# A change to a kernel

A Trainium2 kernel in Tile for eight cores. Each change is traced through the code before it is run; then its result is given, and at the end why.

## The inputs

From the reference program:

~~~python
kernel_name = 'mk_adj_ffn_d1_adj_r2_8a59fe'
~~~

The reference program's inputs, by name, type and shape, before any split over the cores:

~~~text
x: bfloat16 [8, 2048, 128]
adj: bfloat16 [2048, 2048]
L0_gnn_W: bfloat16 [128, 128]
L0_ffn_router_w: bfloat16 [8, 128]
L0_ffn_w1: bfloat16 [8, 128, 128]
L0_ffn_b1: bfloat16 [8, 128]
L0_ffn_w2: bfloat16 [8, 128, 128]
L0_ffn_b2: bfloat16 [8, 128]
~~~

## The kernel

This version passes the check below.

~~~python
import concourse.bass as bass
import concourse.tile as tile
from concourse import mybir
from concourse.libnrt import ArmIdentity, get_fabric
from concourse.masks import make_identity
BF = mybir.dt.bfloat16
F32 = mybir.dt.float32
ALU = mybir.AluOpType
ACT = mybir.ActivationFunctionType
PSUM = bass.MemoryType.PSUM
DRAM = bass.MemoryType.DRAM
ET = mybir.EngineType
E = 8
SHIFT = 0.125
ORDER = (
    "agg P 0 0 0;agg P 0 1 0;agg P 0 1 1;agg P 1 0 0;agg P 1 1 1;agg P 1 0 1;agg P 0 0 1;agg P 1 1 0;"
    "agg P 3 1 0;agg P 3 0 0;agg P 2 1 0;agg P 2 1 1;agg P 2 0 0;agg P 3 0 1;agg P 4 0 0;agg P 2 0 1;"
    "agg P 4 1 1;agg P 4 0 1;agg P 5 0 0;agg P 6 0 1;agg P 6 1 1;agg P 6 0 0;agg P 7 0 0;agg P 7 0 1;"
    "agg P 5 0 1;agg P 7 1 0;agg P 5 1 1;relu D 0 0;w G 5;agg P 4 1 0;relu D 0 1;agg P 3 1 1;agg P 7 1 1;"
    "add D 0;agg P 5 1 0;agg P 6 1 0;bn D 0 0;agg P 0 2 0;bn D 0 1;agg P 1 2 1;relu A 1 0;tpx P 0;relu A 1 1;"
    "ag D 0;agg P 2 2 1;w G 6;agg P 4 2 1;x1T A 0;add D 1;agg P 5 2 1;pow G 0;agg P 0 2 1;bn D 1 1;lg P 0;"
    "agg P 5 2 0;bn D 1 0;tpx P 1;w G 7;enter G;rt D 0;agg P 6 2 1;agg P 6 3 0;x1T A 1;tok G 0 2;agg P 3 2 0;"
    "agg P 1 2 0;ag D 1;agg P 2 2 0;agg P 4 2 0;df D 0;pow G 1;lg P 1;tok D 0 1;agg P 7 2 1;tanh A 0;"
    "agg P 3 2 1;cm D 0;tok D 0 0;ctp P 0;agg P 7 2 0;tok G 0 3;tp P 0 0;tok D 1 0;cT A 0;tp P 0 2;agg P 6 2 0;"
    "rt D 1;cw S 0;agg P 1 3 1;tp P 0 1;tok G 1 1;relu A 2 0;agg P 7 3 1;tp P 0 3;agg P 5 3 1;relu A 2 1;"
    "df D 1;agg P 2 3 1;xt G 0;add D 2;tp P 1 0;tanh A 1;agg P 3 3 0;tokT A 0;cm D 1;agg P 7 3 0;bn D 2 1;"
    "ctp P 1;tpx P 2;bn D 2 0;cb S 0 0;h P 0 0 0;cT A 1;h P 0 0;cw S 1;ag D 2;agg P 3 3 1;cb S 0 1;h P 0 1 0;"
    "gelu A 0 0;x1T D 2;pow G 2;h P 0 1;cb S 0 2;tok D 1 3;lg P 2;tok D 1 2;tp P 1 1;agg P 0 3 0;cb S 0 3;"
    "gelu A 0 1;agg P 0 3 1;h P 0 2 0;tok D 2 1;tok G 2 2;rt D 2;h P 0 2;agg P 1 3 0;cb S 1 0;agg P 4 3 1;"
    "gelu A 0 2;agg P 5 3 0;cmul D 0 0;cb S 1 2;df G 2;agg P 2 3 0;agg P 6 3 1;cmul D 0 1;tp P 1 2;agg P 4 3 0;"
    "tanh A 2;tp P 1 3;h P 0 3 0;cmul G 0 2;cm D 2;relu A 3 0;h P 0 3;ctp P 2;y P 0 0;relu A 3 1;cT D 2;"
    "tokT A 1;add D 3;cw S 2;y P 0 1;tok D 2 3;cb S 1 3;gelu A 0 3;bn D 3 1;tpx P 3;cb S 1 1;og D 0 0;"
    "h P 1 0 0;tok G 2 0;h P 1 0;bn D 3 0;x1T A 3;h P 1 1 0;h P 1 1;ag D 3;gelu A 1 0;snd G 0 0;tp P 2 3;"
    "lg P 3;cb S 2 3;tp P 2 2;cmul D 0 3;tp P 2 1;y P 0 2;pow G 3;cb S 2 2;gelu A 1 1;cb S 2 0;cmul D 1 0;"
    "h P 1 2 0;tp P 2 0;cb S 2 1;h P 1 2;tok G 3 1;rt D 3;y P 0 3;tokT A 2;h P 1 3 0;gelu A 1 2;h P 1 3;"
    "og D 0 1;df G 3;y P 1 0;st S 0 0;cmul D 1 1;gelu A 1 3;snd G 0 1;tok D 3 3;h P 2 0 0;cmul D 1 2;xt G 1;"
    "h P 2 0;y P 1 1;tanh A 3;gelu A 2 0;cm D 3;cmul D 1 3;ctp P 3;y P 1 2;tok G 3 0;tok D 3 2;y P 1 3;cT A 3;"
    "cmul D 2 0;xt G 2;cw S 3;tp P 3 0;h P 2 1 0;og D 1;h P 2 1;st S 0 1;tp P 3 3;h P 2 2 0;gelu A 2 1;h P 2 2;"
    "snd G 1;y P 2 0;xt G 3;gelu A 2 2;tp P 3 1;cmul D 2 1;h P 2 3 0;cb S 3 0;h P 2 3;cb S 3 3;tp P 3 2;"
    "y P 2 1;gelu A 2 3;cb S 3 1;tokT D 3;cmul D 2 2;cb S 3 2;h P 3 0 0;h P 3 0;og D 2 0;h P 3 1 0;h P 3 1;"
    "gelu A 3 0;cmul D 2 3;snd G 2 0;y P 2 2;gelu A 3 1;y P 2 3;cmul D 3 0;st S 1;h P 3 2 0;h P 3 2;og D 2 1;"
    "h P 3 3 0;snd G 2 1;h P 3 3;gelu A 3 2;cmul D 3 1;y P 3 0;st S 2 0;gelu A 3 3;y P 3 1;cmul D 3 2;og D 3 0;"
    "y P 3 2;cmul D 3 3;snd G 3 0;st S 2 1;y P 3 3;og D 3 1;snd G 3 1;st S 3 0;st S 3 1"
)
HALVED = (0, 2, 3)
def input_shard_spec():
    return {"x": (None, ("core_a", "core_b", "hbm"), None)}
def kernel(tc, ins, outs):
    nc = tc.nc
    x, adj = ins["x"], ins["adj"]
    W, rw = ins["L0_gnn_W"], ins["L0_ffn_router_w"]
    w1, b1, w2, b2 = (ins["L0_ffn_" + k] for k in ("w1", "b1", "w2", "b2"))
    out = outs[0]
    sync, act, dve, pool, pe = nc.sync, nc.scalar, nc.vector, nc.gpsimd, nc.tensor
    cms = [
        tc.tile_pool(name="sb", bufs=1),
        tc.tile_pool(name="ps", bufs=1, space=PSUM),
        tc.tile_pool(name="dr", bufs=1, space=DRAM),
        tc.manual_schedule(),
    ]
    sb, ps, dr, _ = [c.__enter__() for c in cms]
    pcount = [0]
    def bank(b, shape, dt=F32):
        pcount[0] += 1
        return ps.tile(shape, dt, name=f"pb{b}_{pcount[0]}", offset=2048 * b)
    hcount = [0]
    def hps():
        hcount[0] += 1
        return bank(4 + 2 * (hcount[0] % 2), [128, 1024])
    xs = sb.tile([128, 8, 2, 128], BF, name="xs")
    arow = sb.tile([128, 2, 2048], BF, name="arow", tag="cb", bufs=4)
    acol = [sb.tile([128, 2, 2, 256], BF, name=f"acol{i}", tag="ge", bufs=16) for i in range(4)]
    w1r = sb.tile([128, E, 128], BF, name="w1r", tag="gc", bufs=8)
    w2r = sb.tile([128, E, 128], BF, name="w2r", tag="gc", bufs=8)
    Wr = sb.tile([128, 128], BF, name="Wr")
    rwr = sb.tile([8, 128], BF, name="rwr")
    b1r = sb.tile([1, E * 128], BF, name="b1r")
    b2x = sb.tile([128, 4, 128], BF, name="b2x")
    junk = sb.tile([128, 512], BF, name="junk")
    dve.memset(junk[:], 0.0)
    xv = x.rearrange("b (p h) f -> p b (h f)", h=2)
    av = adj.rearrange("(rq i jh) n -> i rq jh n", i=4, jh=4)
    sync.dma_start(out=xs[:].rearrange("p b h f -> p b (h f)"), in_=xv)
    pid_a = act.partition_id()
    sync.dma_start(out=Wr[:], in_=W[:, :])
    pid_s = sync.partition_id()
    rv = adj[bass.ds(pid_a * 256, 256), :].rearrange("(p h) m -> p (h m)", h=2)
    act.dma_start(out=arow[:].rearrange("p h m -> p (h m)"), in_=rv)
    for i in range(4):
        eng, pid = ((act, pid_a), (sync, pid_s))[i % 2]
        eng.dma_start(
            out=acol[i][:].rearrange("p j h n -> p (j h) n"), in_=av[i, :, :, bass.ds(pid * 256, 256)]
        )
    sync.dma_start(out=rwr[:], in_=rw[:, :])
    sync.dma_start(out=b1r[:], in_=b1.rearrange("(o e) h -> o (e h)", o=1))
    sync.dma_start(out=w1r[:], in_=w1.rearrange("e d h -> d e h"))
    sync.dma_start(out=w2r[:], in_=w2.rearrange("e h d -> h e d"))
    ident = sb.tile([128, 128], BF, name="ident")
    make_identity(nc, ident[:])
    cen = sb.tile([128, 128], BF, name="cen")
    dve.tensor_scalar(cen[:], ident[:], 1.0 / 128, None, ALU.subtract)
    ones = sb.tile([128, 1], BF, name="ones")
    dve.memset(ones[:], 1.0)
    brow = sb.tile([1, 128], BF, name="brow")
    dve.memset(brow[:], 1.0 / (128 * SHIFT))
    mhalf = sb.tile([128, 4], F32, name="mhalf")
    dve.memset(mhalf[:], -0.5)
    epsc = sb.tile([128, 1], F32, name="epsc")
    dve.memset(epsc[:], 1e-5)
    shiftc = sb.tile([128, 1], F32, name="shiftc")
    dve.memset(shiftc[:], SHIFT)
    tiny = sb.tile([128, 1], F32, name="tiny")
    dve.memset(tiny[:], 1e-30)
    scr = sb.tile([128, 1], F32, name="scr")
    act.activation(scr[:], epsc[:], ACT.Sqrt)
    pool.memset(b2x[:], 0.0)
    cmp_ = [sb.tile([128, 128], BF, name=f"cm{g}") for g in range(4)]
    for c_ in cmp_:
        pool.memset(c_[:], 0.0)
    def warm(n, b):
        jp = bank(b, [128, 512])
        for _ in range(n):
            pe.matmul(jp[:], lhsT=junk[:, 0:128], rhs=junk[:], start=True, stop=True)
    warm(8, 7)
    wps = bank(0, [128, 128])
    xT = sb.tile([128, 16, 128], BF, name="xT")
    xtps = []
    for half in range(2):
        xtp = bank(1 + half, [128, 8, 128], BF)
        for i in range(8):
            t = half * 8 + i
            pe.transpose(xtp[:, i, :], xs[:, t // 2, t % 2, :], ident[:])
        xtps.append(xtp)
    pe.matmul(wps[:], lhsT=cen[:], rhs=Wr[:], start=True, stop=True)
    Wc = sb.tile([128, 128], BF, name="Wc")
    st1 = sb.tile([128, 16, 6], F32, name="st1")
    def stats(lo, hi):
        for t in range(lo, hi):
            dve.bn_stats(st1[:, t, :], xs[:, t // 2, t % 2, :])
    stats(0, 7)
    act.copy(xT[:, 0:8, :], xtps[0][:])
    dve.tensor_copy(xT[:, 8:16, :], xtps[1][:])
    act.copy(Wc[:], wps[:])
    stats(7, 16)
    hps_, hwr = [], {}
    for qd in range(4):
        hp = bank(3 + qd, [128, 2, 2, 128])
        for i in range(4):
            pe.matmul(hp[:, i // 2, i % 2, :], lhsT=xT[:, qd * 4 + i, :], rhs=Wc[:], start=True, stop=True)
        hps_.append(hp)
        if qd >= 2:
            hwr[qd] = sb.tile([128, 2, 2, 128], BF, name=f"hwr{qd}")
            act.copy(hwr[qd][:], hp[:])
    v1 = sb.tile([128, 16], F32, name="v1")
    v2 = sb.tile([128, 16], F32, name="v2")
    dve.tensor_tensor(v1[:], st1[:, :, 1], st1[:, :, 4], ALU.subtract)
    dve.tensor_tensor(v2[:], st1[:, :, 2], st1[:, :, 5], ALU.add)
    dve.scalar_tensor_tensor(v1[:], v1[:], 32.0, v1[:], ALU.mult, ALU.mult)
    dve.tensor_tensor(v1[:], v1[:], v2[:], ALU.add)
    rstd1 = sb.tile([128, 16], F32, name="rstd1")
    act.activation(rstd1[:], v1[:], ACT.Sqrt, scale=1.0 / 128, bias=epsc[:, 0:1])
    dve.reciprocal(rstd1[:], rstd1[:])
    hw = [sb.tile([128, 2, 4, 128], BF, name=f"hw{i}") for i in range(2)]
    def scale(qd):
        eng, src = (dve, hps_[qd]) if qd < 2 else (pool, hwr[qd])
        eng.tensor_tensor(
            hw[qd // 2][:, :, 2 * (qd % 2) : 2 * (qd % 2) + 2, :].rearrange("p h b o -> p b h o"),
            src[:],
            rstd1[:, 4 * qd : 4 * qd + 4].rearrange("p (b h) -> p b h", h=2).unsqueeze(3).to_broadcast([128, 2, 2, 128]),
            ALU.mult,
        )
    for qd in (0, 2, 3):
        scale(qd)
    S = [sb.tile([128, 2, 2, 128], BF, name=f"S{j}") for j in range(8)]
    avw = arow[:].rearrange("p h (rq j k) -> p h j k rq", j=8, k=2)
    sps = {}
    def s_row(j):
        sps[j] = bank((7, 0, 1, 2, 5, 6, 0, 1)[j], [128, 2, 2, 128])
        for k in range(2):
            for h in range(2):
                pe.matmul(sps[j][:, k, h, :], lhsT=avw[:, h, j, k], rhs=ident[:], start=(k == 0 and h == 0), stop=False)
    def s_col(j):
        for k in range(2):
            pe.matmul(
                sps[j][:, k], lhsT=ident[:], rhs=acol[j // 2][:, j % 2, k, :].rearrange("p (c h) -> p h c", h=2),
                start=False, stop=k == 1,
            )
        if j in (3, 5, 7):
            dve.tensor_scalar(S[j][:], sps[j][:], 0.0, None, ALU.max)
        else:
            act.activation(S[j][:], sps[j][:], ACT.Relu)
    dps = bank(7, [128, 2])
    def s_sum(j):
        for k in range(2):
            for h in range(2):
                pe.matmul(
                    dps[:, h : h + 1], lhsT=S[j][:, k, h, :], rhs=ones[:],
                    start=(j == 0 and k == 0 and h == 0), stop=(j == 7 and k == 1 and h == 1),
                )
    for f, js in (
        (s_row, (0, 1, 2, 3)), (s_col, (0, 1)), (s_row, (4, 5)), (s_col, (2, 3)), (s_col, (4, 5)), (s_row, (6, 7)),
        (s_col, (6, 7)), (scale, (1,)), (s_sum, (0, 1, 2, 3, 4, 5)), (lambda n: warm(n, 3), (1,)), (s_sum, (6, 7)),
    ):
        for j in js:
            f(j)
    sqd = sb.tile([128, 2], F32, name="sqd")
    act.activation(sqd[:], dps[:], ACT.Sqrt, bias=tiny[:, 0:1])
    dis = sb.tile([128, 2], F32, name="dis")
    dve.reciprocal(dis[:], sqd[:])
    z = [sb.tile([128, 2, 4, 128], BF, name=f"z{i}") for i in range(2)]
    diag = sb.tile([128, 2, 128], BF, name="diag")
    ndis = sb.tile([128, 2], F32, name="ndis")
    negd = sb.tile([128, 2], F32, name="negd")
    for i in range(2):
        for h in range(2):
            dve.tensor_scalar(z[i][:, h], hw[i][:, h], dis[:, h : h + 1], None, ALU.mult)
        if i == 0:
            dve.scalar_tensor_tensor(negd[:], sqd[:], -1.0, sqd[:], ALU.mult, ALU.mult)
            for h in range(2):
                dve.tensor_scalar(diag[:, h, :], ident[:], negd[:, h : h + 1], None, ALU.mult)
    dve.tensor_scalar(ndis[:], dis[:], -1.0, None, ALU.mult)
    every = [[sb.tile([128, 2, 4, 128], BF, name=f"every{i}_{j}") for j in range(8)] for i in range(2)]
    acm = tc.collective(replica_groups=[list(range(8))], shared_outs=[e[:] for ee in every for e in ee], sems=8)
    ag = acm.__enter__()
    SEMS = [[0], [1], [2, 3], [4, 5], [6, 7], [8, 9, 10], [11, 12, 13], [14, 15]]
    due = [0] * 8
    def trigger(i):
        s_ = next(k for k, v in enumerate(SEMS) if i in v)
        due[s_] += ag.remote_dma_broadcast_einops(
            every[i // 8][i % 8][:], z[i // 8][i % 8 :: 8], remote_sem=ag.sems[s_], repeat="R p h b o -> S (R p) h b o"
        )
    def arrive(s_):
        ag.wait_inc(ag.sems[s_], due[s_], acquire=[every[i // 8][i % 8][:] for i in SEMS[s_]])
    nxt = 0
    for i in range(16):
        trigger(i)
        while nxt < 5 and SEMS[nxt][-1] <= i - 4:
            arrive(nxt)
            nxt += 1
    for t in range(4):
        sync.dma_start(out=b2x[t:32:4, t, :], in_=b2[:, :])
    w1c = sb.tile([128, E, 128], BF, name="w1c")
    w1p = bank(2, [128, 1024])
    for i in range(2):
        pe.matmul(w1p[:, 512 * i : 512 * i + 512], lhsT=cen[:], rhs=w1r[:, 4 * i : 4 * i + 4, :], start=True, stop=False)
        pe.matmul(w1p[:, 512 * i : 512 * i + 512], lhsT=brow[:], rhs=b1r[:, 512 * i : 512 * i + 512], start=False, stop=True)
    act.copy(w1c[:].rearrange("p e h -> p (e h)"), w1p[:])
    warm(1, 6)
    rwp = bank(7, [128, 8], BF)
    pe.transpose(rwp[:, 0:8], rwr[:], ident[0:8, 0:8])
    rwt = sb.tile([128, E], BF, name="rwt")
    dve.tensor_copy(rwt[:], rwp[:, 0:8])
    w2s = sb.tile([128, E, 128], BF, name="w2s")
    dve.tensor_scalar(w2s[:], w2r[:], 0.5, None, ALU.mult)
    dve.tensor_scalar(b2x[:], b2x[:], 0.5, None, ALU.mult)
    act.activation(scr[:], epsc[:], ACT.Gelu)
    acc = [bank(g, [128, 2, 2, 128]) for g in range(4)]
    for g in range(4):
        for h in range(2):
            pe.matmul(
                acc[g][:, h], lhsT=diag[:, h, :], rhs=z[g // 2][:, h, 2 * (g % 2) : 2 * (g % 2) + 2, :],
                start=h == 0, stop=False,
            )
    rwp2 = bank(6, [128, 8])
    pe.matmul(rwp2[:, 0:8], lhsT=cen[:], rhs=rwt[:], start=True, stop=True)
    rwc = sb.tile([128, E], BF, name="rwc")
    dve.tensor_copy(rwc[:], rwp2[:, 0:8])
    rec = [sb.tile([128, 8, 512], BF, name=f"rec{g}") for g in range(4)]
    T = {}
    def new(key, shape, dt=BF, **kw):
        T[key] = sb.tile(shape, dt, name=key.replace(" ", "_"), **kw)
        return T[key]
    def flat(ap):
        return ap.rearrange("p a b c -> p (a b) c")
    left = [16] * 4
    def agg(en, j, g, k):
        left[g] -= 1
        for h in range(2):
            pe.matmul(
                acc[g][:, h], lhsT=S[j][:, k, h, :], rhs=every[g // 2][j][:, k, 2 * (g % 2) : 2 * (g % 2) + 2, :],
                start=False, stop=(left[g] == 0 and h == 1),
            )
    def relu(en, g, h):
        r = T[f"r{g}"] if f"r{g}" in T else new(f"r{g}", [128, 2, 2, 128], tag="r", bufs=2)
        if en is act:
            act.activation(r[:, h], acc[g][:, h], ACT.Relu, scale=ndis[:, h : h + 1])
        else:
            dve.tensor_scalar(r[:, h], acc[g][:, h], ndis[:, h : h + 1], 0.0, ALU.mult, ALU.max)
    def add(en, g):
        x1 = new(f"x1{g}", [128, 4, 128])
        en.tensor_tensor(
            x1[:].rearrange("p (b h) c -> p b h c", h=2), T[f"r{g}"][:].rearrange("p h b c -> p b h c"),
            xs[:, 2 * g : 2 * g + 2], ALU.add,
        )
    def bn(en, g, k):
        st = T[f"st{g}"] if f"st{g}" in T else new(f"st{g}", [128, 4, 6], F32)
        for t in (2 * k, 2 * k + 1):
            dve.bn_stats(st[:, t, :], T[f"x1{g}"][:, t, :])
    def ag_(en, g):
        mv = new(f"mv{g}", [128, 4, 2], F32)
        for t in range(4):
            dve.bn_aggr(mv[:, t, :], T[f"st{g}"][:, t, :])
        dve.tensor_scalar(new(f"ve{g}", [128, 4], F32)[:], mv[:, :, 1], 1e-5, None, ALU.add)
    def pow_(en, g):
        pool.tensor_tensor(new(f"rs{g}", [128, 4], F32)[:], T[f"ve{g}"][:], mhalf[:], ALU.pow)
    def tok(en, g, t):
        tk = T[f"tok{g}"] if f"tok{g}" in T else new(f"tok{g}", [128, 4, 128])
        en.tensor_scalar(
            tk[:, t, :], T[f"x1{g}"][:, t, :], T[f"mv{g}"][:, t, 0:1], T[f"rs{g}"][:, t : t + 1], ALU.subtract, ALU.mult
        )
    def tp(en, g, t):
        pe.transpose(T[f"tp{g}"][:, t, :], T[f"tok{g}"][:, t, :], ident[:])
    def tokT(en, g):
        o_ = new(f"tokT{g}", [128, 4, 128])
        if en is act:
            act.activation(o_[:], T[f"tp{g}"], ACT.Identity, bias=shiftc[:, 0:1])
        else:
            dve.tensor_scalar(o_[:], T[f"tp{g}"], SHIFT, None, ALU.add)
    def tpx(en, g):
        bk = T[f"bk{g}"] = bank(g, [128, 1024], BF)
        T[f"tp{g}"] = bk[:, 0:512].rearrange("p (t c) -> p t c", t=4)
        T[f"px{g}"] = bk[:, 512:1024].rearrange("p (t c) -> p t c", t=4)
        T[f"lp{g}"] = bk[:, 512:576].bitcast(F32).rearrange("p (t e) -> p t e", t=4)
        T[f"cp{g}"] = bk[:, 512:640]
        for t in range(4):
            pe.transpose(T[f"px{g}"][:, t, :], T[f"x1{g}"][:, t, :], ident[:])
    def x1T(en, g):
        o_ = new(f"x1T{g}", [128, 4, 128], tag="x1T", bufs=2)
        (act.copy if en is act else dve.tensor_copy)(o_[:], T[f"px{g}"])
    def lg(en, g):
        for t in range(4):
            pe.matmul(T[f"lp{g}"][:, t, :], lhsT=T[f"x1T{g}"][:, t, :], rhs=rwc[:], start=True, stop=True)
    def rt(en, g):
        l_ = new(f"lg{g}", [128, 4, E], F32)
        dve.tensor_tensor(l_[:], T[f"lp{g}"], T[f"rs{g}"][:].unsqueeze(2).to_broadcast([128, 4, E]), ALU.mult)
        mx = new(f"mx{g}", [128, 4, 8], F32)
        for t in range(4):
            dve.max(mx[:, t, :], l_[:, t, :])
        dve.tensor_tensor(new(f"mk{g}", [128, 4, E], F32)[:], l_[:], mx[:, :, 1:2].to_broadcast([128, 4, E]), ALU.is_ge)
    def df(en, g):
        sm, d_, mx, l_ = new(f"sm{g}", [128, 4], F32), new(f"df{g}", [128, 4, E], F32), T[f"mx{g}"], T[f"lg{g}"]
        en.tensor_tensor(sm[:], mx[:, :, 0], mx[:, :, 1], ALU.add)
        if en is dve:
            dve.scalar_tensor_tensor(d_[:], sm[:].unsqueeze(2).to_broadcast([128, 4, E]), -0.5, l_[:], ALU.mult, ALU.add)
        else:
            pool.tensor_scalar(sm[:], sm[:], 0.5, None, ALU.mult)
            pool.tensor_tensor(d_[:], l_[:], sm[:].unsqueeze(2).to_broadcast([128, 4, E]), ALU.subtract)
    def tanh(en, g):
        act.activation(T[f"df{g}"][:], T[f"df{g}"][:], ACT.Tanh)
    def cm(en, g):
        d_, mk = T[f"df{g}"], T[f"mk{g}"]
        c_ = cmp_[g][:, 0:32].rearrange("p (e t) -> p t e", t=4)
        if en is dve:
            dve.scalar_tensor_tensor(c_, d_[:], 1.0, mk[:], ALU.add, ALU.mult)
        else:
            pool.tensor_scalar(d_[:], d_[:], 1.0, None, ALU.add)
            pool.tensor_tensor(c_, d_[:], mk[:], ALU.mult)
    def xt(en, g):
        pool.tensor_tensor(new(f"xt{g}", [128, 4, 128])[:], T[f"tok{g}"][:], T[f"x1{g}"][:], ALU.add)
    def ctp(en, g):
        pe.transpose(T[f"cp{g}"], cmp_[g][:], ident[:])
    def cT(en, g):
        o_ = new(f"cT{g}", [128, 128])
        (act.copy if en is act else dve.tensor_copy)(o_[:], T[f"cp{g}"])
    def cw(en, g):
        T[f"cd{g}"] = dr.tile([E, 512], BF, name=f"cd{g}")
        sync.dma_start(out=T[f"cd{g}"][:].rearrange("e (t p) -> (e t) p", t=4), in_=T[f"cT{g}"][0:32, :])
    def cb(en, g, e2):
        if f"cb{g}" not in T:
            new(f"cb{g}", [128, 4, 1024], tag="cb", bufs=4)
        n, k, lo, hi = (4, e2 % 2, 256 * (e2 // 2), 256 * (e2 // 2) + 256) if g in HALVED else (2, e2, 0, 512)
        sync.dma_start(
            out=T[f"cb{g}"][:, e2, :].rearrange("p (e t) -> p e t", e=n),
            in_=T[f"cd{g}"][n * k : n * k + n, lo:hi].unsqueeze(0).to_broadcast([128, n, hi - lo]),
        )
    def h_(en, g, e2, i=1):
        if i == 0:
            T[f"hp{g}{e2}"] = hps()
        if g in HALVED:
            for j in (2 * i, 2 * i + 1):
                pe.matmul(
                    T[f"hp{g}{e2}"][:, 256 * j : 256 * j + 256], lhsT=w1c[:, 4 * (e2 % 2) + j, :],
                    rhs=T[f"tokT{g}"][:, 2 * (e2 // 2) : 2 * (e2 // 2) + 2, :].rearrange("p t c -> p (t c)"),
                    start=j % 2 == 0, stop=j % 2 == 1,
                )
            return
        pe.matmul(
            T[f"hp{g}{e2}"][:, 512 * i : 512 * i + 512], lhsT=w1c[:, 2 * e2 + i, :],
            rhs=T[f"tokT{g}"][:].rearrange("p t c -> p (t c)"), start=True, stop=True,
        )
    def gelu(en, g, e2):
        ge = new(f"ge{g}{e2}", [128, 2, 512], tag="ge", bufs=16)
        act.activation(ge[:].rearrange("p a b -> p (a b)"), T[f"hp{g}{e2}"][:], ACT.Gelu)
    def cmul(en, g, e2):
        gc = new(f"gc{g}{e2}", [128, 1024], tag="gc", bufs=8)
        en.tensor_tensor(gc[:], T[f"ge{g}{e2}"][:].rearrange("p a b -> p (a b)"), T[f"cb{g}"][:, e2, :], ALU.mult)
    def y(en, g, e2):
        n, half, k = (4, e2 // 2, e2 % 2) if g in HALVED else (2, 0, e2)
        ts = range(2 * half, 2 * half + 2) if g in HALVED else range(4)
        yk = f"yp{g}{half}"
        if k == 0:
            if g < 3 and half:
                T[yk] = T[f"yp{g}"][:, 2:4, :]
            else:
                T[f"yp{g}"] = bank(0 if half else g, [128, 4, 128])
                T[yk] = T[f"yp{g}"][:, 0 : len(ts), :]
            for t in ts:
                pe.matmul(T[yk][:, t - ts[0], :], lhsT=T[f"cT{g}"][:], rhs=b2x[:, t, :], start=t == ts[0], stop=False)
        for t in ts:
            for i in range(n):
                c = 1024 // n * i + 128 * (t - ts[0])
                pe.matmul(
                    T[yk][:, t - ts[0], :], lhsT=T[f"gc{g}{e2}"][:, c : c + 128], rhs=w2s[:, n * k + i, :],
                    start=False, stop=(k == 8 // n - 1 and i == n - 1 and t == ts[-1]),
                )
    def og(en, g, half=None):
        lo, hi = (0, 4) if half is None else (2 * half, 2 * half + 2)
        dve.tensor_tensor(
            rec[g][:, 0, 128 * lo : 128 * hi].rearrange("p (t c) -> p t c", c=128), T[f"yp{g}{half or 0}"],
            T[f"xt{g}"][:, lo:hi, :], ALU.add,
        )
    def w(en, s_):
        arrive(s_)
        if s_ == 7:
            acm.__exit__(None, None, None)
    PA = {}
    for kk in range(128):
        a = ArmIdentity(kk, n=128)
        PA[a.logical] = a.pa
    shared = [r[:, 1:8, :] for r in rec]
    def mask(s, d):
        return get_fabric().get_dma_mask(s.rid, int(s.se_id), d.rid, int(d.se_id))
    cc = []
    o = out.rearrange("b (r p h) d -> b p r (h d)", r=8, h=2)
    def piece(g, t):
        return (g, 0, 512) if t is None else (g, 256 * t, 256 * t + 256)
    def enter(en):
        cc.append(tc.collective(replica_groups=[list(range(8))], shared_outs=shared, sems=10))
        cc.append(cc[0].__enter__())
    def parts(g, t):
        if g < 3:
            return [(2 * g + (t or 0), 0, 8)]
        return [(6 + 2 * t, 0, 4), (7 + 2 * t, 4, 8)]
    def snd(en, g, t=None):
        h, ps_ = cc[1], parts(g, t)
        g, lo, hi = piece(g, t)
        for arm in tc.SwitchCoreId([ET.Pool], n=128):
            me = arm.logical % 8
            sem = next(s_ for s_, a_, b_ in ps_ if a_ <= me < b_)
            p = PA[arm.logical - me]
            if me != 0:
                h.remote_dma(
                    rec[g][:, me, lo:hi], rec[g][:, 0, lo:hi], remote_sem=h.sems[sem], pid=p.pnc,
                    routing_id=p.rid, dma_engine_mask=mask(arm.pa, p),
                )
            elif g == 0 and lo == 0:
                h.wait_entry_barrier(synchronizes=shared)
    def st(en, g, t=None):
        h, ps_ = cc[1], parts(g, t)
        g, lo, hi = piece(g, t)
        for arm in tc.SwitchCoreId([ET.Pool, ET.SP], n=128):
            if arm.logical % 8 == 0:
                for s_, a_, b_ in ps_:
                    tot = sum(mask(PA[arm.logical + r], arm.pa).bit_count() for r in range(max(a_, 1), b_))
                    h.wait_inc(h.sems[s_], tot, acquire=[rec[g][:, max(a_, 1) : b_, lo:hi]])
                    for b in range(lo // 256, hi // 256):
                        sync.dma_start(out=o[2 * g + b, :, a_:b_], in_=rec[g][:, a_:b_, 256 * b : 256 * b + 256])
    fns = dict(
        agg=agg, relu=relu, add=add, bn=bn, ag=ag_, pow=pow_, tok=tok, tp=tp, tokT=tokT, lg=lg, tpx=tpx, x1T=x1T, rt=rt, df=df, tanh=tanh,
        cm=cm, xt=xt, ctp=ctp, cT=cT, cb=cb, h=h_, gelu=gelu, cmul=cmul, y=y, og=og, w=w, cw=cw, enter=enter, snd=snd, st=st,
    )
    engs = dict(P=pe, A=act, D=dve, G=pool, S=sync)
    for item in ORDER.split(";"):
        nm, en, *args = item.split()
        fns[nm](engs[en], *(int(a_) for a_ in args))
    cc[0].__exit__(None, None, None)
    for c in reversed(cms):
        c.__exit__(None, None, None)
~~~

## The check

Each version is built for the chip and then run in the instruction-level simulator with its race detector on. The run must end, and the outputs must be finite and agree with the reference within bounds. A version can fail by a data race, a semaphore race, a deadlock, NaN or inf, wrong values, a read of memory that it has not written, or a refusal by the build. The simulator fills memory that was never written with NaN and refuses most reads of bytes that still belong to an earlier tile. Tile gives a tile its slot at its first write; tiles of one tag take their slots in the order in which the code first writes them, while other ready work may be reordered; a deadlock over slots is found when the kernel is built.

## Change 1, to the kernel above

~~~diff
--- before.py
+++ after.py
@@ -5,6 +5,7 @@
 from concourse.masks import make_identity
 BF = mybir.dt.bfloat16
 F32 = mybir.dt.float32
+I32 = mybir.dt.int32
 ALU = mybir.AluOpType
 ACT = mybir.ActivationFunctionType
 PSUM = bass.MemoryType.PSUM
@@ -13,36 +14,43 @@
 E = 8
 SHIFT = 0.125
 ORDER = (
-    "agg P 0 0 0;agg P 0 1 0;agg P 0 1 1;agg P 1 0 0;agg P 1 1 1;agg P 1 0 1;agg P 0 0 1;agg P 1 1 0;"
-    "agg P 3 1 0;agg P 3 0 0;agg P 2 1 0;agg P 2 1 1;agg P 2 0 0;agg P 3 0 1;agg P 4 0 0;agg P 2 0 1;"
-    "agg P 4 1 1;agg P 4 0 1;agg P 5 0 0;agg P 6 0 1;agg P 6 1 1;agg P 6 0 0;agg P 7 0 0;agg P 7 0 1;"
-    "agg P 5 0 1;agg P 7 1 0;agg P 5 1 1;relu D 0 0;w G 5;agg P 4 1 0;relu D 0 1;agg P 3 1 1;agg P 7 1 1;"
-    "add D 0;agg P 5 1 0;agg P 6 1 0;bn D 0 0;agg P 0 2 0;bn D 0 1;agg P 1 2 1;relu A 1 0;tpx P 0;relu A 1 1;"
-    "ag D 0;agg P 2 2 1;w G 6;agg P 4 2 1;x1T A 0;add D 1;agg P 5 2 1;pow G 0;agg P 0 2 1;bn D 1 1;lg P 0;"
-    "agg P 5 2 0;bn D 1 0;tpx P 1;w G 7;enter G;rt D 0;agg P 6 2 1;agg P 6 3 0;x1T A 1;tok G 0 2;agg P 3 2 0;"
-    "agg P 1 2 0;ag D 1;agg P 2 2 0;agg P 4 2 0;df D 0;pow G 1;lg P 1;tok D 0 1;agg P 7 2 1;tanh A 0;"
-    "agg P 3 2 1;cm D 0;tok D 0 0;ctp P 0;agg P 7 2 0;tok G 0 3;tp P 0 0;tok D 1 0;cT A 0;tp P 0 2;agg P 6 2 0;"
-    "rt D 1;cw S 0;agg P 1 3 1;tp P 0 1;tok G 1 1;relu A 2 0;agg P 7 3 1;tp P 0 3;agg P 5 3 1;relu A 2 1;"
-    "df D 1;agg P 2 3 1;xt G 0;add D 2;tp P 1 0;tanh A 1;agg P 3 3 0;tokT A 0;cm D 1;agg P 7 3 0;bn D 2 1;"
-    "ctp P 1;tpx P 2;bn D 2 0;cb S 0 0;h P 0 0 0;cT A 1;h P 0 0;cw S 1;ag D 2;agg P 3 3 1;cb S 0 1;h P 0 1 0;"
-    "gelu A 0 0;x1T D 2;pow G 2;h P 0 1;cb S 0 2;tok D 1 3;lg P 2;tok D 1 2;tp P 1 1;agg P 0 3 0;cb S 0 3;"
-    "gelu A 0 1;agg P 0 3 1;h P 0 2 0;tok D 2 1;tok G 2 2;rt D 2;h P 0 2;agg P 1 3 0;cb S 1 0;agg P 4 3 1;"
-    "gelu A 0 2;agg P 5 3 0;cmul D 0 0;cb S 1 2;df G 2;agg P 2 3 0;agg P 6 3 1;cmul D 0 1;tp P 1 2;agg P 4 3 0;"
-    "tanh A 2;tp P 1 3;h P 0 3 0;cmul G 0 2;cm D 2;relu A 3 0;h P 0 3;ctp P 2;y P 0 0;relu A 3 1;cT D 2;"
-    "tokT A 1;add D 3;cw S 2;y P 0 1;tok D 2 3;cb S 1 3;gelu A 0 3;bn D 3 1;tpx P 3;cb S 1 1;og D 0 0;"
-    "h P 1 0 0;tok G 2 0;h P 1 0;bn D 3 0;x1T A 3;h P 1 1 0;h P 1 1;ag D 3;gelu A 1 0;snd G 0 0;tp P 2 3;"
-    "lg P 3;cb S 2 3;tp P 2 2;cmul D 0 3;tp P 2 1;y P 0 2;pow G 3;cb S 2 2;gelu A 1 1;cb S 2 0;cmul D 1 0;"
-    "h P 1 2 0;tp P 2 0;cb S 2 1;h P 1 2;tok G 3 1;rt D 3;y P 0 3;tokT A 2;h P 1 3 0;gelu A 1 2;h P 1 3;"
-    "og D 0 1;df G 3;y P 1 0;st S 0 0;cmul D 1 1;gelu A 1 3;snd G 0 1;tok D 3 3;h P 2 0 0;cmul D 1 2;xt G 1;"
-    "h P 2 0;y P 1 1;tanh A 3;gelu A 2 0;cm D 3;cmul D 1 3;ctp P 3;y P 1 2;tok G 3 0;tok D 3 2;y P 1 3;cT A 3;"
-    "cmul D 2 0;xt G 2;cw S 3;tp P 3 0;h P 2 1 0;og D 1;h P 2 1;st S 0 1;tp P 3 3;h P 2 2 0;gelu A 2 1;h P 2 2;"
-    "snd G 1;y P 2 0;xt G 3;gelu A 2 2;tp P 3 1;cmul D 2 1;h P 2 3 0;cb S 3 0;h P 2 3;cb S 3 3;tp P 3 2;"
-    "y P 2 1;gelu A 2 3;cb S 3 1;tokT D 3;cmul D 2 2;cb S 3 2;h P 3 0 0;h P 3 0;og D 2 0;h P 3 1 0;h P 3 1;"
-    "gelu A 3 0;cmul D 2 3;snd G 2 0;y P 2 2;gelu A 3 1;y P 2 3;cmul D 3 0;st S 1;h P 3 2 0;h P 3 2;og D 2 1;"
-    "h P 3 3 0;snd G 2 1;h P 3 3;gelu A 3 2;cmul D 3 1;y P 3 0;st S 2 0;gelu A 3 3;y P 3 1;cmul D 3 2;og D 3 0;"
-    "y P 3 2;cmul D 3 3;snd G 3 0;st S 2 1;y P 3 3;og D 3 1;snd G 3 1;st S 3 0;st S 3 1"
+    "agg P 0 0 1;agg P 0 1 1;agg P 0 0 0;agg P 0 1 0;agg P 1 1 0;agg P 1 0 1;agg P 1 1 1;agg P 1 0 0;"
+    "agg P 3 1 1;agg P 3 1 0;agg P 2 0 0;agg P 2 0 1;agg P 3 0 1;agg P 3 0 0;agg P 5 0 1;agg P 4 1 0;"
+    "agg P 4 0 0;agg P 5 0 0;agg P 4 0 1;agg P 6 0 0;agg P 7 0 1;agg P 6 0 1;agg P 7 0 0;agg P 4 1 1;"
+    "agg P 5 1 1;relu A 0 0;agg P 6 1 1;relu A 0 1;agg P 7 1 1;w G 5;agg P 5 1 0;add D 0;agg P 6 1 0;"
+    "agg P 2 1 1;bn D 0 0;agg P 7 1 0;bn D 0 1;agg P 2 1 0;tpx P 0;ag D 0;relu A 1 0;agg P 0 2 1;agg P 2 2 1;"
+    "relu A 1 1;agg P 0 2 0;w G 6;pow G 0;x1T A 0;agg P 5 2 0;add D 1;agg P 5 3 1;agg P 1 2 1;bn D 1 0;lg P 0;"
+    "tok G 0 3;agg P 1 3 1;bn D 1 1;agg P 1 2 0;rt D 0;tpx P 1;w G 7;tok G 0 1;agg P 4 2 1;agg P 5 2 1;x1T A 1;"
+    "agg P 7 2 0;df D 0;agg P 3 2 1;tok D 0 2;tanh A 0;agg P 7 2 1;cm D 0;agg P 6 3 0;ag D 1;ctp P 0;tp P 0 3;"
+    "lg P 1;agg P 3 2 0;tok D 0 0;cT A 0;pow G 1;agg P 4 2 0;cw S 0;tp P 0 2;tp P 0 1;tp P 0 0;agg P 6 2 0;"
+    "agg P 7 3 0;tokT D 0;tok G 1 0;agg P 2 2 0;tok D 1 1;agg P 6 2 1;rt D 1;h P 0 0 0;tok G 1 2;h P 0 0;"
+    "relu A 2 0;agg P 4 3 1;relu A 2 1;cb S 0 0;df D 1;h P 0 1 0;enter G;h P 0 1;tok D 1 3;cb S 0 3;tanh A 1;"
+    "add D 2;gelu A 0 0;agg P 6 3 1;cm G 1;cb S 0 1;agg P 4 3 0;bn D 2 1;tpx P 2;xt G 1;agg P 0 3 1;bn D 2 0;"
+    "gelu A 0 1;tp P 1 0;ctp P 1;agg P 2 3 0;ag D 2;h P 0 2 0;h P 0 2;cT A 1;x1T D 2;pow G 2;h P 0 3 0;cw S 1;"
+    "cmul D 0 0;h P 0 3;gelu A 0 2;agg P 0 3 0;cb S 0 2;tp P 1 2;lg P 2;tp P 1 3;tok G 2 1;tok D 2 3;"
+    "agg P 3 3 1;gelu A 0 3;rt D 2;agg P 3 3 0;tp P 1 1;agg P 5 3 0;xt G 0;agg P 2 3 1;tokT A 1;agg P 7 3 1;"
+    "cb S 1 1;df D 2;tp P 2 3;agg P 1 3 0;cmul D 0 1;cb S 1 0;tanh A 2;h P 1 0 0;cb S 1 2;h P 1 0;relu A 3 0;"
+    "cm D 2;cmul D 0 3;y P 0 0;cmul G 0 2;relu A 3 1;gelu A 1 0;add D 3;y P 0 1;tok D 2 2;bn D 3 0;ctp P 2;"
+    "tpx P 3;cT A 2;h P 1 1 0;og D 0 0;h P 1 1;x1T A 3;cw S 2;bn D 3 1;h P 1 2 0;snd G 0 0;cb S 1 3;h P 1 2;"
+    "gelu A 1 1;ag D 3;tok G 2 0;y P 0 2;cmul D 1 0;y P 0 3;gelu A 1 2;pow G 3;cmul D 1 1;tp P 2 2;h P 1 3 0;"
+    "cb S 2 0;og D 0 1;lg P 3;tp P 2 1;tp P 2 0;cmul G 1 2;cb S 2 2;h P 1 3;rt D 3;y P 1 0;tokT A 2;cb S 2 1;"
+    "cb S 2 3;gelu A 1 3;y P 1 1;tok D 3 0;df D 3;h P 2 0 0;h P 2 0;og D 1 0;tanh A 3;h P 2 1 0;cm D 3;"
+    "snd G 1 0;tok D 3 1;tp P 3 0;gelu A 2 0;ctp P 3;h P 2 1;tok D 3 2;snd G 0 1;y P 1 2;cT D 3;tok G 3 3;"
+    "cmul D 1 3;cw S 3;gelu A 2 1;st S 0 0;tp P 3 1;h P 2 2 0;cmul D 2 0;h P 2 2;xt G 3;y P 1 3;cmul D 2 1;"
+    "gelu A 2 2;h P 2 3 0;h P 2 3;og D 1 1;tp P 3 2;cr S 3;tp P 3 3;y P 2 0;cmul D 2 2;snd G 1 1;gelu A 2 3;"
+    "st S 1 0;xt G 2;y P 2 1;tokT D 3;st S 0 1;cmul D 2 3;h P 3 0 0;h P 3 0;h P 3 1 0;og D 2 0;h P 3 1;"
+    "gelu A 3 0;sh D 3 0;snd G 2 0;y P 2 2;sh D 3 1;st S 1 1;gelu A 3 1;y P 2 3;cmul D 3 0;h P 3 2 0;h P 3 2;"
+    "og D 2 1;h P 3 3 0;cmul D 3 1;h P 3 3;gelu A 3 2;snd G 2 1;y P 3 0;sh D 3 3;st S 2 0;gelu A 3 3;y P 3 1;"
+    "og D 3 0;cmul D 3 3;snd G 3 0;sh D 3 2;y P 3 3;st S 2 1;og D 3 2;cmul D 3 2;snd G 3 2;st S 3 0;y P 3 2;"
+    "og D 3 1;st S 3 1;snd G 3 1"
 )
-HALVED = (0, 2, 3)
+def unit(g, e2):
+    if g == 3 and e2 >= 2:
+        return 8, 0, 128 * e2, 128 * e2 + 128, e2 - 1
+    half = e2 // 2
+    return 4, 4 * (e2 % 2), 256 * half, 256 * half + 256, half
+def piece(g, p):
+    return (128 * p + 128, 128 * p + 256) if g == 3 and p else (256 * p, 256 * p + 256)
 def input_shard_spec():
     return {"x": (None, ("core_a", "core_b", "hbm"), None)}
 def kernel(tc, ins, outs):
@@ -368,26 +376,36 @@
     def cb(en, g, e2):
         if f"cb{g}" not in T:
             new(f"cb{g}", [128, 4, 1024], tag="cb", bufs=4)
-        n, k, lo, hi = (4, e2 % 2, 256 * (e2 // 2), 256 * (e2 // 2) + 256) if g in HALVED else (2, e2, 0, 512)
+        n, e0, lo, hi, _ = unit(g, e2)
         sync.dma_start(
             out=T[f"cb{g}"][:, e2, :].rearrange("p (e t) -> p e t", e=n),
-            in_=T[f"cd{g}"][n * k : n * k + n, lo:hi].unsqueeze(0).to_broadcast([128, n, hi - lo]),
+            in_=T[f"cd{g}"][e0 : e0 + n, lo:hi].unsqueeze(0).to_broadcast([128, n, hi - lo]),
+        )
+    def cr(en, g):
+        new(f"cs{g}", [128, 4, 1024], tag="cb", bufs=4)
+        sync.dma_start(
+            out=T[f"cs{g}"][0:128:32].rearrange("q a b -> q (a b)"),
+            in_=T[f"cd{g}"][:].rearrange("e t -> (e t)").unsqueeze(0).to_broadcast([4, 4096]),
+        )
+    def sh(en, g, e2):
+        if f"cb{g}" not in T:
+            new(f"cb{g}", [128, 4, 1024], tag="cb", bufs=4)
+        n, e0, lo, hi, _ = unit(g, e2)
+        dve.stream_shuffle(
+            T[f"cb{g}"][:, e2, :].bitcast(I32).rearrange("p (e t) -> p e t", e=n),
+            T[f"cs{g}"][:].rearrange("p a b -> p (a b)").bitcast(I32).rearrange("p (e t) -> p e t", e=E)[:, e0 : e0 + n, lo // 2 : hi // 2],
+            [0] * 32,
         )
     def h_(en, g, e2, i=1):
         if i == 0:
             T[f"hp{g}{e2}"] = hps()
-        if g in HALVED:
-            for j in (2 * i, 2 * i + 1):
-                pe.matmul(
-                    T[f"hp{g}{e2}"][:, 256 * j : 256 * j + 256], lhsT=w1c[:, 4 * (e2 % 2) + j, :],
-                    rhs=T[f"tokT{g}"][:, 2 * (e2 // 2) : 2 * (e2 // 2) + 2, :].rearrange("p t c -> p (t c)"),
-                    start=j % 2 == 0, stop=j % 2 == 1,
-                )
-            return
-        pe.matmul(
-            T[f"hp{g}{e2}"][:, 512 * i : 512 * i + 512], lhsT=w1c[:, 2 * e2 + i, :],
-            rhs=T[f"tokT{g}"][:].rearrange("p t c -> p (t c)"), start=True, stop=True,
-        )
+        n, e0, lo, hi, _ = unit(g, e2)
+        js = range(n // 2 * i, n // 2 * i + n // 2)
+        for j in js:
+            pe.matmul(
+                T[f"hp{g}{e2}"][:, (hi - lo) * j : (hi - lo) * (j + 1)], lhsT=w1c[:, e0 + j, :],
+                rhs=T[f"tokT{g}"][:].rearrange("p t c -> p (t c)")[:, lo:hi], start=j == js[0], stop=j == js[-1],
+            )
     def gelu(en, g, e2):
         ge = new(f"ge{g}{e2}", [128, 2, 512], tag="ge", bufs=16)
         act.activation(ge[:].rearrange("p a b -> p (a b)"), T[f"hp{g}{e2}"][:], ACT.Gelu)
@@ -395,29 +413,27 @@
         gc = new(f"gc{g}{e2}", [128, 1024], tag="gc", bufs=8)
         en.tensor_tensor(gc[:], T[f"ge{g}{e2}"][:].rearrange("p a b -> p (a b)"), T[f"cb{g}"][:, e2, :], ALU.mult)
     def y(en, g, e2):
-        n, half, k = (4, e2 // 2, e2 % 2) if g in HALVED else (2, 0, e2)
-        ts = range(2 * half, 2 * half + 2) if g in HALVED else range(4)
-        yk = f"yp{g}{half}"
-        if k == 0:
-            if g < 3 and half:
-                T[yk] = T[f"yp{g}"][:, 2:4, :]
+        n, e0, lo, hi, p = unit(g, e2)
+        ts, yk = range(lo // 128, hi // 128), f"yp{g}{p}"
+        if e0 == 0:
+            if g < 3 and p:
+                T[yk] = T[f"yp{g}0"]
             else:
-                T[f"yp{g}"] = bank(0 if half else g, [128, 4, 128])
-                T[yk] = T[f"yp{g}"][:, 0 : len(ts), :]
+                T[yk] = bank(p - 1 if p else g, [128, 4, 128])
             for t in ts:
-                pe.matmul(T[yk][:, t - ts[0], :], lhsT=T[f"cT{g}"][:], rhs=b2x[:, t, :], start=t == ts[0], stop=False)
+                pe.matmul(T[yk][:, t, :], lhsT=T[f"cT{g}"][:], rhs=b2x[:, t, :], start=t == ts[0], stop=False)
         for t in ts:
             for i in range(n):
-                c = 1024 // n * i + 128 * (t - ts[0])
+                c = (hi - lo) * i + 128 * (t - ts[0])
                 pe.matmul(
-                    T[yk][:, t - ts[0], :], lhsT=T[f"gc{g}{e2}"][:, c : c + 128], rhs=w2s[:, n * k + i, :],
-                    start=False, stop=(k == 8 // n - 1 and i == n - 1 and t == ts[-1]),
+                    T[yk][:, t, :], lhsT=T[f"gc{g}{e2}"][:, c : c + 128], rhs=w2s[:, e0 + i, :],
+                    start=False, stop=(e0 + n == E and i == n - 1 and t == ts[-1]),
                 )
-    def og(en, g, half=None):
-        lo, hi = (0, 4) if half is None else (2 * half, 2 * half + 2)
+    def og(en, g, p):
+        lo, hi = piece(g, p)
         dve.tensor_tensor(
-            rec[g][:, 0, 128 * lo : 128 * hi].rearrange("p (t c) -> p t c", c=128), T[f"yp{g}{half or 0}"],
-            T[f"xt{g}"][:, lo:hi, :], ALU.add,
+            rec[g][:, 0, lo:hi].rearrange("p (t c) -> p t c", c=128), T[f"yp{g}{p}"][:, lo // 128 : hi // 128, :],
+            T[f"xt{g}"][:, lo // 128 : hi // 128, :], ALU.add,
         )
     def w(en, s_):
         arrive(s_)
@@ -432,42 +448,40 @@
         return get_fabric().get_dma_mask(s.rid, int(s.se_id), d.rid, int(d.se_id))
     cc = []
     o = out.rearrange("b (r p h) d -> b p r (h d)", r=8, h=2)
-    def piece(g, t):
-        return (g, 0, 512) if t is None else (g, 256 * t, 256 * t + 256)
     def enter(en):
         cc.append(tc.collective(replica_groups=[list(range(8))], shared_outs=shared, sems=10))
         cc.append(cc[0].__enter__())
-    def parts(g, t):
+    def parts(g, p):
         if g < 3:
-            return [(2 * g + (t or 0), 0, 8)]
-        return [(6 + 2 * t, 0, 4), (7 + 2 * t, 4, 8)]
-    def snd(en, g, t=None):
-        h, ps_ = cc[1], parts(g, t)
-        g, lo, hi = piece(g, t)
+            return [(2 * g + p, 0, 8)]
+        b = 8 if p else 6
+        return [(b, 0, 4), (b + 1, 4, 8)]
+    def snd(en, g, p):
+        h = cc[1]
+        lo, hi = piece(g, p)
         for arm in tc.SwitchCoreId([ET.Pool], n=128):
             me = arm.logical % 8
-            sem = next(s_ for s_, a_, b_ in ps_ if a_ <= me < b_)
-            p = PA[arm.logical - me]
+            sem = next(s_ for s_, a_, b_ in parts(g, p) if a_ <= me < b_)
+            d = PA[arm.logical - me]
             if me != 0:
                 h.remote_dma(
-                    rec[g][:, me, lo:hi], rec[g][:, 0, lo:hi], remote_sem=h.sems[sem], pid=p.pnc,
-                    routing_id=p.rid, dma_engine_mask=mask(arm.pa, p),
+                    rec[g][:, me, lo:hi], rec[g][:, 0, lo:hi], remote_sem=h.sems[sem], pid=d.pnc,
+                    routing_id=d.rid, dma_engine_mask=mask(arm.pa, d),
                 )
-            elif g == 0 and lo == 0:
+            elif g == 0 and p == 0:
                 h.wait_entry_barrier(synchronizes=shared)
-    def st(en, g, t=None):
-        h, ps_ = cc[1], parts(g, t)
-        g, lo, hi = piece(g, t)
+    def st(en, g, b):
+        h, k = cc[1], 2 if (g, b) == (3, 1) else 1
         for arm in tc.SwitchCoreId([ET.Pool, ET.SP], n=128):
             if arm.logical % 8 == 0:
-                for s_, a_, b_ in ps_:
-                    tot = sum(mask(PA[arm.logical + r], arm.pa).bit_count() for r in range(max(a_, 1), b_))
-                    h.wait_inc(h.sems[s_], tot, acquire=[rec[g][:, max(a_, 1) : b_, lo:hi]])
-                    for b in range(lo // 256, hi // 256):
-                        sync.dma_start(out=o[2 * g + b, :, a_:b_], in_=rec[g][:, a_:b_, 256 * b : 256 * b + 256])
+                for s_, a_, b_ in parts(g, b):
+                    r0 = max(a_, 1)
+                    tot = k * sum(mask(PA[arm.logical + r], arm.pa).bit_count() for r in range(r0, b_))
+                    h.wait_inc(h.sems[s_], tot, acquire=[rec[g][:, r0:b_, 256 * b : 256 * b + 256]])
+                    sync.dma_start(out=o[2 * g + b, :, a_:b_], in_=rec[g][:, a_:b_, 256 * b : 256 * b + 256])
     fns = dict(
         agg=agg, relu=relu, add=add, bn=bn, ag=ag_, pow=pow_, tok=tok, tp=tp, tokT=tokT, lg=lg, tpx=tpx, x1T=x1T, rt=rt, df=df, tanh=tanh,
-        cm=cm, xt=xt, ctp=ctp, cT=cT, cb=cb, h=h_, gelu=gelu, cmul=cmul, y=y, og=og, w=w, cw=cw, enter=enter, snd=snd, st=st,
+        cm=cm, xt=xt, ctp=ctp, cT=cT, cb=cb, h=h_, gelu=gelu, cmul=cmul, y=y, og=og, w=w, cw=cw, cr=cr, sh=sh, enter=enter, snd=snd, st=st,
     )
     engs = dict(P=pe, A=act, D=dve, G=pool, S=sync)
     for item in ORDER.split(";"):
~~~

### Trace

1. Hunks in order.
   - `I32` is added.
   - `ORDER` is rewritten. `cb S 3 *` is gone, `cr S 3` and `sh D 3 *` are new, and `og`/`snd` for group 3 have pieces 0, 2 and 1.
   - `HALVED` becomes `unit` and `piece`.
   - `cb` indexes `cd` by `unit`.
   - `cr` adds a tile `cs3` in tag `cb` (bufs=4). `sh` adds a vector shuffle from `cs3` into `cb3`.
   - `h_` loops over `js`, in the two banks of `hp`.
   - `y` picks `bank(p - 1 if p else g)`. `og` reads piece slices.
   - `parts`, `snd` and `st` use semaphores 0..9, with two sends on 8 or 9.

2. Does each accumulator finish before its `relu`? Group 0 has 16 `agg` items, the last `agg P 7 0 0`, ahead of `relu A 0 0`. Group 1 ends with `agg P 2 1 0`, before `relu A 1 0`. Group 2 ends with `agg P 6 2 1` and group 3 with `agg P 1 3 0`, and each counts to 16 before its `relu`. `left[g]` therefore reaches 0 correctly.

3. Do reads of `every` follow their arrivals? The trigger loop covers semaphores 0 to 4 (pieces 0..7). `w G 5` covers j=0..2 of the second half, and the first such read, `agg P 0 2 1`, comes after it. `w G 6` precedes `agg P 5 2 0` (j=5). `w G 7` precedes `agg P 7 2 0` (j=7), and `agg P 6 3 0` is later still. `enter G` follows `w G 7`, where `acm.__exit__` runs. These are in order.

4. Are the per-group values written before use? `pow G 1` precedes `tok G 1 0` and `rt D 1`. `pow G 3` precedes `rt D 3` and `tok D 3 0`. All four `tok` items of groups 0..3 precede their `tp`, and all four `tp` precede `tokT`. `cm G 1` takes the pool branch on SBUF operands only. `xt G 2` stands before `og D 2 0`, and `xt G 3` before `og D 3 0`. In bank g, `x1T` reads `px` before `lg` overwrites those columns, and `rt` reads `lp` before `ctp` does. All four groups keep that order.

5. Could the `hp` pair deadlock in this order? `h P 0 2 0` follows `gelu A 0 0`, `h P 1 3 0` follows `gelu A 1 1`, and `h P 3 3 0` follows `gelu A 3 1`. Each new pair comes after the reader of the pair two back, so the slots turn over.

6. Matmul starts in `h_`. For unit (3,2), n=8 and the width is 128. i=0 gives js 0..3 at columns 0..511, and i=1 gives js 4..7 at 512..1023. `start=j == js[0]` clears the bank's bits once and the other three columns find them clear and overwrite, which is the idiom the Trainium skill's PSUM page states. For n=4 the width is 256, with js 0,1 and 2,3. Correct.

7. `y` banks. For (3,0) p=0 the tile is in bank 3, for (3,2) p=1 in bank 0, and for (3,3) p=2 in bank 1. The earlier owners of banks 0 and 1 were last read by `og D 0 1` and `og D 1 1`, both earlier in `ORDER`. For g<3 and p=1, `T[yk] = T[f"yp{g}0"]`, and the start at t=2 clears bits only after the group of t=0,1 has ended. For e0=0 and n=8, stop comes at i=7, t=ts[0]. `og` slices by the same t, so the indices agree.

8. Tag `gc` (8 slots: w1r, w2r, then six products). The seventh product, `cmul G 1 2`, takes w1r's slot. `cmul D 2 0` takes that of product 0 0, after `y P 0 0`. `cmul D 3 2`, the sixteenth, takes that of 1 3, after `y P 1 3`. Tag `cb`: arow, cb0, cb1, cb2, then cs3 takes arow's slot and cb3 takes cb0's. All `cmul` of group 0 precede `sh D 3 0`. No slot cycle.

9. Semaphores. `parts(3, 0)` gives 6 and 7; p=1 and p=2 both give 8 and 9. Could `st S 3 1` be met early by a mix of the two sends? It waits for `tot = k * sum(...)` with k=2, the whole of both sends, so any mix is complete. Groups 0..2 use 2g+p = 0..5. The entry barrier branch `g == 0 and p == 0` is still the first `snd`. Core 0 stores columns 256..511 of its own row after `og D 3 2` and `og D 3 1`. This closes.

10. Shapes of `cr` and `sh`. `cd3` [8,512] flattens to 4096 and is broadcast to 4 rows. The destination `T["cs3"][0:128:32]` has 4 partitions of 4096 elements. In `sh`, unit (3,0) has an output of 512 words as 4 x 128 and an input at words 0..127 of each of experts 0..3. Unit (3,3) has 8 x 64, with words 192..255. These match, and every unit of cb3 is written before its `cmul`. Both operands are SBUF, on the vector engine, with the same 4-byte dtype. Could int32 round bf16 pairs? The vector page says integer operands are converted and exact only below 2^24. Whether the shuffle skips that conversion the Trainium skill does not say.

11. Who writes the bytes that `sh` reads? The input is `T[f"cs{g}"][:]`, all 128 partitions. The only writer of cs3 is `cr`, which fills partitions 0, 32, 64 and 96. No memset names cs3. Partitions 1..31, 33..63, 65..95 and 97..127 were last written in that slot by arow's DMA, `act.dma_start(out=arow...)`. Does the mask close this? `[0] * 32` makes each output lane take lane 0 of its quadrant, so the values delivered would be right. The instruction's operand still names 128 partitions, and all of them stream into the engine. The check refuses most reads of bytes still belonging to an earlier tile, and 124 of the 128 partitions are such bytes. `sh D 3 0` is the first read, on every core and every schedule. Only a checker that follows the mask would let it through, and no printed line shows that.

12. Weighing. Order, banks, slots, semaphore totals and indices all close. The remaining faults are the read by `sh` of cs3 partitions that `cr` does not write, and the weaker question of int32 conversion. The first is met earlier and does not depend on schedule. The forecast is a refusal at the first shuffle, as a read of another tile's data. A pass remains possible if only the selected lanes count as read.

Verdict before the run: it reads memory that it has not written, or goes out of bounds (chance of passing: 42 in 100).

### Result

The version read memory that it had not written, or went out of bounds.

~~~text
concourse.bass_interp.WorkerFailure: Worker process crashed during simulation: 2 (exit code 1), 3 (exit code 1), 4 (exit code 1), 5 (exit code 1), 7 (exit code 1), 8 (exit code 1)
Worker 2 raised RuntimeError: Attempt to read data for sbuf tensor cs3_1422 (id: 167) accessed memory that's potentially conflicting with
- arow_105 (line 79, id: 7)
(The other workers' errors are in this exception's `raised`, and on stderr.)
~~~

## Trying a fix

Step 11 found this fault: worker 2's read of `cs3_1422` meets bytes of `arow_105`, because `cr` fills 4 of the 128 partitions that `sh` names. The other 124 need a writer; a memset ahead of the DMA supplies it and keeps the small broadcast and the shuffle.

~~~diff
--- before.py
+++ after.py
@@ -383,5 +383,5 @@
         )
     def cr(en, g):
-        new(f"cs{g}", [128, 4, 1024], tag="cb", bufs=4)
+        pool.memset(new(f"cs{g}", [128, 4, 1024], tag="cb", bufs=4)[:], 0.0)
         sync.dma_start(
             out=T[f"cs{g}"][0:128:32].rearrange("q a b -> q (a b)"),
~~~

The memset becomes the first write of `cs3`, so it waits for the readers of `arow` and leaves all 128 partitions owned and finite. The DMA then overwrites partitions 0, 32, 64 and 96, ordered by Tile, and `sh` waits for both. No space or slot is added, and the order of first writes in tag `cb` stays. What may still be hidden is a conversion of int32 words in the shuffle, or the doubled count on semaphores 8 and 9. Chance of passing: 85 in 100.

The patched version passed the check.

The run confirms that one whole-tile write ahead of the DMA satisfies the check, and that the values agree with the shuffle's int32 view and `k = 2` kept; the patched version was not run on a chip. It only quiets the check: mask `[0] * 32` picks lanes that `cr` had already filled. The DMA of `cr` now waits for a Pool memset of 4096 elements per partition.

## Why change 1 failed

The rule is the check's, stated above and confirmed by the run: most reads of bytes of an earlier tile are refused, here whatever the mask later discards. Before the change `cb` wrote all 128 partitions of group 3's tile, and `cmul` read only those. On a chip the stale lanes would be read and dropped, if the mask acts as written; that is not run.

The trace in hindsight. The forecast was right, and step 11 decided it. Its count of 124 holds.

Step 9 stands: recounted, k=2 covers the sends of p=1 and p=2.

Step 12 left a pass possible if only the selected lanes count as read; the failing run settles that against the mask. Step 10 left open whether the shuffle rounds int32 words; the patched version keeps the int32 view and passes in the simulator, which settles nothing about the chip.

To carry over. When the writers fill only part of a tile and a later instruction reads the tile, compare, for this check, the bytes written with those the operand names. For a shuffle these are not only the partitions that the mask selects.
